# A change to a kernel

A Trainium2 kernel in raw Bass. Each change is traced through the code before it is run; then its result is given, and at the end why.

## The inputs

From the reference program:

~~~python
kernel_name = 'mk_vit_tower_d2_tok_img4096_r4_d197e6'
~~~

The reference program's inputs, by name, type and shape:

~~~text
x: float32 [32, 64, 64, 2]
L0_tok_A_abslog: float32 [64, 64]
L0_tok_A_phase: float32 [64, 64]
L0_attn_Wq: float32 [1024, 1024]
L0_attn_Wk: float32 [1024, 1024]
L0_attn_Wv: float32 [1024, 1024]
L0_attn_Wo: float32 [1024, 1024]
L0_ffn_w_idx: int32 [1024, 1024]
L0_ffn_absmax: float32 [16384]
L0_ffn_bias: float32 [1024]
L1_attn_W_in: float32 [4096, 1024]
L1_attn_conv_w: float32 [2048, 4]
L1_attn_conv_b: float32 [2048]
L1_attn_Wx: float32 [96, 2048]
L1_attn_dt_ln_w: float32 [64]
L1_attn_b_ln_w: float32 [16]
L1_attn_c_ln_w: float32 [16]
L1_attn_Wdt: float32 [2048, 64]
L1_attn_dt_bias: float32 [2048]
L1_attn_A: float32 [2048, 16]
L1_attn_D_param: float32 [2048]
L1_attn_W_out: float32 [1024, 2048]
L1_ffn_W_base: float32 [1024, 1024]
L1_ffn_b_base: float32 [1024]
L1_ffn_W_router: float32 [8, 1024]
L1_ffn_A: float32 [8, 16, 1024]
L1_ffn_B: float32 [8, 1024, 16]
~~~

## The kernel

This version passes the check below. Parts that the changes do not touch are left out, as marked.

~~~python
from contextlib import ExitStack
import numpy as np
import concourse.bass as bass
from concourse import mybir
F32 = mybir.dt.float32
F32R = mybir.dt.float32r
BF16 = mybir.dt.bfloat16
I32 = mybir.dt.int32
ALU = mybir.AluOpType
ACT = mybir.ActivationFunctionType
AXX = mybir.AxisListType.X
P = 128
NSEQ, S, E = 32, 64, 1024
NMODE = 64
KC = E // P
NB = 8
NBLK = NSEQ // NB
T = NB * S
DI = 2048
DC = DI // P
NST, RDT, TAPS = 16, 64, 4
PRM = RDT + 2 * NST
NEXP, RANK = 8, 16
LORA_SCALE = 2.0
PI = float(np.pi)
# ... lines 26 to 29 left out
QKV0, WO0, FFN0, WIN0, GATE0, WOUT0, LA0, LB0, BASE0, NSTRIP = 0, 24, 32, 40, 56, 72, 88, 89, 90, 98
RAW = 2
SPL = 4
AHEAD = 3
G = NST // 2
NQ = NST // 4
XT = T // P
RING = 3
CCOL = {}
def constants():
    cols, at = [], 0
    def put(name, a):
        nonlocal at
        a = np.asarray(a, np.float32).reshape(P, -1)
        CCOL[name] = (at, a.shape[1])
        at += a.shape[1]
        cols.append(a)
# ... lines 47 to 53 left out
    ang = np.tile(np.repeat(ang, 2, axis=0), (2, 1))
# ... lines 55 to 70 left out
    put("t32", np.tile(np.arange(32), (P, 1)))
    put("t32x32", np.tile(32 * np.arange(32), (P, 1)))
# ... lines 73 to 76 left out
    put("tie", np.tile(np.tile(np.arange(NEXP, 0, -1), T // P), (P, 1)))
    return np.concatenate(cols, 1)
CONST_ARRAY = constants()
NCONST = CONST_ARRAY.shape[1]
TURN_HI, TURN_LO = 6.28125, 2 * PI - 6.28125
PI_IN = 3.1415925
LN_EXP = "natural_log_exp_and_others"
ROUND = 12582912.0
TAB_SIN, TAB_A, TAB_E, TAB_STEPS = [8, 16, 24, 32], 47, 49, 75
def bf16_parts(x):
    parts, rest = [], np.float32(x)
    for _ in range(3):
        bits = int(rest.view(np.uint32))
        top = np.uint32((bits + 0x7FFF + ((bits >> 16) & 1)) & 0xFFFF0000).view(np.float32)
        parts.append(float(top))
        rest = np.float32(rest - top)
    assert float(rest) == 0.0
    return parts
def code_parts(code):
    return [(n, p) for n, p in enumerate(bf16_parts(code)) if p != 0.0]
CODES = [(i, c) for i, c in enumerate(NF4) if c != 0.0]
MASKS = 6
HALF = KC * P // 2
def strip_use(i0, jj, n):
    return i0 // n + jj * (4 // n)
class Own:
    def __init__(self, eng, sem, start=0):
        self.eng, self.sem, self.start, self.n = eng, sem, start, 0
    def link(self, ins):
        self.n += 1
        ins.then_inc(self.sem, 1)
        self.eng.wait_ge(self.sem, self.start + self.n)
def tower(nc, ins, out, nblk=NBLK, stop=9):
    with ExitStack() as ctx:
        def sem(name):
            return ctx.enter_context(nc.semaphore(name))
        def sb(name, shape, dt=F32, c=ctx):
            return c.enter_context(nc.sbuf_tensor("sb_" + name, shape, dt))
        h0 = nc.dram_tensor("h_after_tok", [NBLK, P, KC, T], F32, kind="Internal").ap()
        w_ffn = nc.dram_tensor("w_ffn_dequantized", [KC, P, KC * P], F32, kind="Internal").ap()
        gates = nc.dram_tensor("gates", [NBLK, DC, P, T], F32, kind="Internal").ap()
# ... lines 118 to 124 left out
        def C(name, a=0, n=None):
            c0, w = CCOL[name]
            return cst[:, c0 + a:c0 + (w if n is None else a + n)]
# ... lines 128 to 151 left out
        raw = sb("raw", [P, RAW, KC, P])
        wh = sb("wh", [P, SPL, KC, P], F32R)
        wl = sb("wl", [P, SPL, KC, P], F32R)
# ... lines 155 to 157 left out
            xh = sb("xh", [P, KC, T], F32R, c)
            xl = sb("xl", [P, KC, T], F32R, c)
# ... lines 160 to 201 left out
            du = sb("du", [P, T], F32, c)
            spt = sb("spt", [P, 2, T], F32, c)
            dlt = sb("dlt", [P, 2, T], F32, c)
# ... lines 205 to 209 left out
        psg = ctx.enter_context(nc.psum_tensor("psg", [P, 4, 512], F32))
        psx = ctx.enter_context(nc.psum_tensor("psx", [P, 4, 512], F32))
# ... lines 212 to 228 left out
        s_raw = [sem(f"s_raw{n}") for n in range(RAW)]
        s_wh, s_wl, s_strip = sem("s_wh"), sem("s_wl"), sem("s_strip")
        s_h = sem("s_h")
        s_out = sem("s_out")
        s_upd = sem("s_upd")
        s_mean, s_xc, s_sq, s_squ = sem("s_mean"), sem("s_xc"), sem("s_sq"), sem("s_squ")
        s_r0, s_xh, s_xl = sem("s_r0"), sem("s_xh"), sem("s_xl")
# ... lines 236 to 248 left out
        s_bt, s_dgB = sem("s_bt"), sem("s_dgB")
        s_tr, s_duT, s_ur = sem("s_tr"), sem("s_duT"), sem("s_ur")
        s_hst, s_hld = sem("s_hst"), sem("s_hld")
        s_part, s_fin = sem("s_part"), sem("s_fin")
        s_fx = sem("s_fx")
        s_settle = sem("s_settle")
        s_own = {n: sem(f"s_own_{n}") for n in ("norm", "soft", "conv", "scale", "prm", "sp", "y", "route")}
        s_dm, s_sp, s_sp1, s_sp2, s_dlt = sem("s_dm"), sem("s_sp"), sem("s_sp1"), sem("s_sp2"), sem("s_dlt")
# ... lines 257 to 262 left out
            "s_rout", "s_w16", "s_wTm", "s_wT", "s_hw", "s_hwh", "s_hwl"))
        s_rex = sem("s_rex")
        s_lora = sem("s_lora")
        CR_STRIP, CR_WL, CR_UPD, CR_CONV, CR_U, CR_GT = 1, 2, 4, 4, 2, 4
        CR_F, CR_MK = 2, 16
        CR_DM, CR_DLT, CR_SCAN, CR_Y = 2, 1, 2, 2
        block = ctx.enter_context(nc.Block())
        LNU = 4 * KC
        SCALES = 3 + 2 * KC
        def strip_done(b, i):
            return b * NSTRIP + i + 1 + CR_STRIP
        def settle(eng):
            eng.sem_inc(s_settle, 1)
        def loop(eng, n):
            settle(eng)
            return eng.Fori(0, n)
        def filter_tables_act(act):
            for t in range(4):
                act.wait_ge(s_tab, TAB_SIN[t])
                act.activation(tab[:, t, :, :], tab[:, t, :, :], ACT.Sin, bias=0.0).then_inc(s_tabA, 1)
            act.wait_ge(s_tab, TAB_A)
            act.activation(gco[:, 0:2, :], gco[:, 0:2, :], ACT.Sin).then_inc(s_tabA, 1)
            act.wait_ge(s_tab, TAB_E)
            act.activation(etab[:, :, :, :], etab[:, :, :, :], ACT.Exp).then_inc(s_tabA, 1)
            act.activation(gco[:, 2, :], mode[:, 0, :], ACT.Exp).then_inc(s_tabA, 1)
        @block.sync
        def _(sp):
# ... lines 290 to 299 left out
            def load_dq(m, q):
                sp.dma_start(dqi[:, q, :], ins["w_idx"][m, :, q * HALF:(q + 1) * HALF]).then_inc(s_dqi[q], 16)
                sp.dma_start(dqa[:, q, :], ins["absmax"][m, :, q * HALF:(q + 1) * HALF]).then_inc(s_dqi[q], 16)
            def store_dq(m, q):
                sp.wait_ge(s_dq, m * 2 + q + 1)
                sp.dma_start(w_ffn[m, :, q * HALF:(q + 1) * HALF], dqw[:, q, :]).then_inc(s_dqw[q], 16)
# ... lines 306 to 318 left out
            sp.wait_ge(s_h0, 16 * NBLK)
            def strips(b, i0, n4, src, s0):
                with loop(sp, n4) as jj:
                    for q in range(4):
                        i = i0 + q
                        sp.wait_ge(s_wl, b * NSTRIP + jj * 4 + (i - RAW) + 1 + CR_WL)
                        sp.dma_start(raw[:, i % RAW, :, :].rearrange("p k c -> p (k c)"), src[jj * 4 + (s0 + q)]
                                     ).then_inc(s_raw[i % RAW], 16)
            for b in range(nblk):
                if b == 0:
                    sp.dma_start(u[:, 0:KC, :], h0[0]).then_inc(s_h, 16)
                if stop >= 2:
                    strips(b, QKV0, 6, ins["w"], 0)
                    strips(b, WO0, 2, ins["w"], WO0)
                if stop >= 3:
                    strips(b, FFN0, 2, w_ffn, 0)
                if stop >= 4:
# ... lines 336 to 339 left out
                    for q in range(2):
                        sp.dma_start(wdt[:, q, :], ins["wdt"][q]).then_inc(s_wdt[q], 16)
                    strips(b, GATE0, 4, ins["w"], GATE0 - KC)
                    for i in range(WOUT0, WOUT0 + 4):
                        sp.wait_ge(s_wl, b * NSTRIP + i - RAW + 1 + CR_WL)
                        sp.dma_start(raw[:, i % RAW, :, :].rearrange("p k c -> p (k c)"), ins["w"][i - KC]
                                     ).then_inc(s_raw[i % RAW], 16)
                    for q in range(2):
                        sp.wait_ge(s_gst[q], b * (16 * (DC // 2)) + 16 * (DC // 2) + 16)
                        sp.wait_ge(s_bc[q], b * (NST // 2) + NST // 2)
                    settle(sp)
                    for m in range(DC):
# ... lines 352 to 355 left out
                        if m < DC - 2:
                            sp.wait_ge(s_dm, b * DC + m + 1 + CR_DM)
                            sp.dma_start(wdt[:, q, :], ins["wdt"][m + 2]).then_inc(s_wdt[q], 16)
                    sp.wait_ge(s_p, b * DC * G + DC * G)
                    settle(sp)
# ... lines 361 to 365 left out
                if stop >= 5:
                    for i in range(LA0, NSTRIP):
                        sp.wait_ge(s_wl, b * NSTRIP + i - RAW + 1 + CR_WL)
                        sp.dma_start(raw[:, i % RAW, :, :].rearrange("p k c -> p (k c)"), ins["w"][i - KC]
                                     ).then_inc(s_raw[i % RAW], 16)
                done = {1: 0, 2: 8, 3: 16, 4: 24, 5: 40}[min(stop, 5)]
                if stop >= 2:
                    sp.wait_ge(s_upd, b * 40 + done + CR_UPD)
                else:
                    sp.wait_ge(s_h, 16 * b + 16)
                sp.dma_start(out[b], h[:, :, :]).then_inc(s_out, 16)
            sp.wait_ge(s_out, nblk * 16 + 16)
        @block.gpsimd
        def _(pool):
            pool.sem_inc(s_out, 16)
            pool.wait_ge(s_tab, TAB_A)
            for n, (_, code) in enumerate(CODES):
                for part, value in code_parts(code):
                    ins_ = pool.tensor_scalar(dg[:, n, part, :], C("ident"), value, None, ALU.mult)
            ins_.then_inc(s_dg, 1)
            pool.wait_ge(s_tab, TAB_STEPS)
            with pool.Fori(0, S // 2) as jj:
                for q in range(2):
                    f = jj * 2 + q
                    pool.wait_ge(s_px, f + 1)
                    pool.tensor_tensor(kmul[:, q, :, :].rearrange("p k (a b) -> p (k a) b", a=4),
                                       tab[:, 3, bass.ds(f, 1), :].rearrange("p o a -> p (o a)").unsqueeze(2).to_broadcast([P, 32, 32]),
                                       tab[:, 1, bass.ds(f, 1), :].to_broadcast([P, 32, 32]), ALU.mult).then_inc(s_py, 1)
            def split(b, i0, jj=0):
                i = b * NSTRIP + jj * 4 + i0
                pool.wait_ge(s_wh, i + 1)
                pool.tensor_tensor(wl[:, i0 % SPL, :, :], raw[:, i0 % RAW, :, :],
                                   wh[:, i0 % SPL, :, :].bitcast(F32), ALU.subtract).then_inc(s_wl, 1)
            def splits(b, i0, i1):
                for i in range(i0, i1):
                    split(b, i)
            def split_loop(b, i0, n4):
                with loop(pool, n4) as jj:
                    for q in range(4):
                        split(b, i0 + q, jj)
            pool.wait_ge(s_h0, 16 * NBLK)
            pool.sem_inc(s_wl, CR_WL)
            for b in range(nblk):
# ... lines 409 to 413 left out
                if stop >= 4:
                    split_loop(b, WIN0, 8)
                    splits(b, WOUT0, WOUT0 + AHEAD)
                    for q in range(2):
                        pool.wait_ge(s_bc[q], b * (NST // 2) + NST // 2)
                        pool.wait_ge(s_gst[q], b * (16 * (DC // 2)) + 16 * (DC // 2) + 16)
                    settle(pool)
# ... lines 421 to 433 left out
        def _(act):
            A = act.activation
# ... lines 436 to 439 left out
            with act.Fori(0, KC) as jj:
                for q in range(2):
                    act.wait_ge(s_dqi[q], jj * 32 + 32)
                    act.wait_ge(s_mk, jj * 30 + q * 15 + 1)
                    A(dqf[:, q, :], dqi[:, q, :], ACT.Copy).then_inc(s_dqf, 1)
                    for c in range(4):
                        f = jj * 8 + q * 4 + c
                        act.wait_ge(s_filt, f + 1 + CR_F)
                        A(hT[:, :, :, bass.ds(f, 1)].rearrange("p k c o -> p k (c o)"),
                          psg[:, c % 2, 0:KC * NSEQ].rearrange("p (k c) -> p k c", k=KC), ACT.Copy).then_inc(s_hT, 1)
            def split(b, i0, jj=0):
                act.wait_ge(s_raw[i0 % RAW], 16 * (b * (NSTRIP // RAW) + strip_use(i0, jj, RAW) + 1))
                if i0 < 4:
                    act.wait_ge(s_strip, b * NSTRIP + CR_STRIP)
                else:
                    act.wait_ge(s_strip, strip_done(b, jj * 4 + (i0 - SPL)))
                A(wh[:, i0 % SPL, :, :], raw[:, i0 % RAW, :, :], ACT.Copy).then_inc(s_wh, 1)
            def norm(b, L):
                for k in range(KC):
                    act.wait_ge(s_xc, b * LNU + L * KC + k + 1)
                    if L == 0 and b >= 1:
                        act.wait_ge(s_strip, strip_done(b - 1, NSTRIP - 1))
                    A(xh[:, k, :], xc[:, k, :], ACT.Copy).then_inc(s_xh, 1)
                    if k >= 2:
                        act.wait_ge(s_squ, b * LNU + L * KC + k - 1)
                    A(sq[:, k % 2, :], xc[:, k, :], ACT.Square).then_inc(s_sq, 1)
                act.wait_ge(s_squ, b * LNU + L * KC + KC)
                own = Own(act, s_act, b * U_ACT + min(L, 3) + L // 3)
                own.link(A(tA[:, :], psx[:, 1, :], ACT.Ln, bias=C("eps_ln")))
                A(tB[:, :], tA[:, :], ACT.Exp, scale=-0.5).then_inc(s_r0, 1)
            U_ACT = 4 + 1
            act.wait_ge(s_h0, 16 * NBLK)
            for b in range(nblk):
# ... lines 473 to 517 left out
                if stop >= 4:
# ... lines 519 to 527 left out
                    def soft(m):
                        x = psg[:, 2, :]
                        dt_bias = conv[:, m, TAPS + 1:TAPS + 2]
                        at = b * 3 * DC + 3 * m
                        act.wait_ge(s_dlt, b * DC + m + CR_DLT)
                        act.wait_ge(s_dm, b * DC + m + 1 + CR_DM)
                        A(spt[:, 0, :], x, ACT.Abs, bias=dt_bias).then_inc(s_sp, 1)
                        A(dlt[:, m % 2, :], x, ACT.Relu, bias=dt_bias).then_inc(s_sp, 1)
                        act.wait_ge(s_sp, at + 2)
                        A(x, spt[:, 0, :], ACT.Exp, scale=-1.0).then_inc(s_sp, 1)
                        act.wait_ge(s_sp, at + 3)
                        A(spt[:, 1, :], x, ACT.Identity, bias=C("one")).then_inc(s_sp1, 1)
                        act.wait_ge(s_sp1, b * DC + m + 1)
                        A(spt[:, 0, :], spt[:, 1, :], ACT.Ln).then_inc(s_sp2, 1)
                    def transposed(m):
                        act.wait_ge(s_tr, b * DC + m + 1)
                        if m >= 2:
                            act.wait_ge(s_ur, b * DC * G + (m - 1) * G)
                        A(duT[:, m % 2, :], psg[:, 3, :], ACT.Copy).then_inc(s_duT, 1)
                    def diagonal(m):
                        act.wait_ge(s_y, b * DC + m - 1 + CR_Y)
                        A(dgD[:, m % 2, :], C("ident"), ACT.Copy, scale=conv[:, m, TAPS + 2:TAPS + 3]).then_inc(s_dgD, 1)
                    def parts(m):
                        act.wait_ge(s_acc, b * DC * NQ + m * NQ + NQ)
                        if m >= 1:
                            act.wait_ge(s_fin, b * DC + m)
                        for r in range(2):
                            ins_ = A(twin[:, r, :], psg[:, r, :], ACT.Copy)
                        ins_.then_inc(s_part, 1)
                    def decay(m, k):
                        act.wait_ge(s_dlt, b * DC + m + 1 + CR_DLT)
                        if m * NQ + k >= RING:
                            act.wait_ge(s_scan, b * DC * G + m * G + 2 * k + 2 - 2 * RING + CR_SCAN)
                        for n in range(4):
                            ins_ = A(dA[:, (m * NQ + k) % RING, :, n, 1:S], dlt[:, m % 2, :].rearrange("p (b s) -> p b s", b=NB)[:, :, 1:S],
                                     ACT.Exp, scale=a_sb[:, m * NST + 4 * k + n:m * NST + 4 * k + n + 1])
                        ins_.then_inc(s_dA, 1)
                    def prm_square():
                        act.wait_ge(s_prm, 2 * b + 1)
                        A(sq[0:PRM, 0, :], psx[0:PRM, 0, :], ACT.Square).then_inc(s_prms, 1)
                    def prm_root():
                        act.wait_ge(s_prm, 2 * b + 2)
                        own = Own(act, s_act, b * U_ACT + 3)
                        own.link(A(tA[0:PRM, :], psx[0:PRM, 1, :], ACT.Ln, bias=C("eps_rms")[0:PRM, :]))
                        A(tB[0:PRM, :], tA[0:PRM, :], ACT.Exp, scale=-0.5).then_inc(s_prmA, 1)
                    def prm_high():
                        act.wait_ge(s_xs, b + 1)
                        A(xsh[0:PRM, :], xs[0:PRM, :], ACT.Copy).then_inc(s_xsh, 1)
                    def spread_even(k):
                        act.wait_ge(s_hst, 16 * b + 16)
                        for n in (4 * k, 4 * k + 2):
                            act.wait_ge(s_bcm, b * NST + n + 1)
                            A((cb_lo, cb_hi)[n // 8][:, n // 4 % 2, :, n % 4, :],
                              psx[:, n % 4, :].rearrange("p (b s) -> p b s", b=NB), ACT.Copy).then_inc(s_bc[0], 1)
                    for m in range(DC):
# ... lines 583 to 589 left out
                        if m == 0:
                            A(pick[0:PRM, :, :], C("ident", RDT + NST, NST)[0:PRM, :].unsqueeze(2).to_broadcast([PRM, NST, P]),
                              ACT.Copy).then_inc(s_pick, 1)
                        if m == 1:
                            prm_square()
# ... lines 595 to 603 left out
                            soft(0)
                        if m == 9:
                            diagonal(0)
                        if m == 11:
                            transposed(0)
                    act.preload_act_table_set(LN_EXP)
                    act.wait_ge(s_z, b + 1)
                    decay(0, 0)
                    decay(0, 1)
                    for m in range(DC):
# ... lines 614 to 617 left out
                            parts(m - 1)
                        decay(m, 3)
                        if m < DC - 1:
                            diagonal(m + 1)
                            decay(m + 1, 0)
                            transposed(m + 1)
                            decay(m + 1, 1)
                    parts(DC - 1)
                    act.wait_ge(s_y, (b + 1) * DC + CR_Y)
                    for m in range(DC):
                        A(yh[:, m, :], u[:, m, :], ACT.Copy).then_inc(s_yh, 1)
                    if stop >= 5:
                        with loop(act, 4) as jj:
# ... lines 631 to 635 left out
                if stop >= 5:
# ... lines 637 to 640 left out
                    act.wait_ge(s_wTm, b + 1)
                    A(wT[:, :], psx[:, 1, :], ACT.Copy).then_inc(s_wT, 1)
                    act.wait_ge(s_hw, b + 1)
                    A(hwh[:, :], wT[:, :], ACT.Copy).then_inc(s_hwh, 1)
                    for i in range(BASE0 + 2, NSTRIP):
                        split(b, i)
        @block.tensor
        def _(pe):
# ... lines 649 to 668 left out
                        ins_.then_inc(s_filt, 1)
            def strip(b, i0, jj, bank, X, Xl, start=True, stop_=True, k0=0):
                pe.wait_ge(s_wl, b * NSTRIP + jj * 4 + i0 + 1 + CR_WL)
                s_ = i0 % SPL
                n = 0
                for w_, x_ in ((wh, X), (wl, X), (wh, Xl)):
                    for k in range(KC):
                        ins_ = mm(psg[:, bank, :], w_[:, s_, k, :], x_[:, k0 + k, :],
                                  start=start and n == 0, stop=stop_ and n == 3 * KC - 1)
                        n += 1
                return ins_.then_inc(s_strip, 1)
            def normed(b, L):
                return (lambda k: pe.wait_ge(s_xh, b * LNU + L * KC + k + 1),
                        lambda k: pe.wait_ge(s_xl, b * LNU + L * KC + k + 1))
            def stat(b, L, k):
                pe.wait_ge(s_sq, b * LNU + L * KC + k + 1)
                mm(psx[:, 1, :], C("mean"), sq[:, k % 2, :], start=(k == 0), stop=(k == KC - 1)).then_inc(s_squ, 1)
            def strip_pair(b, i0, jj, banks, X, Xl, ready, one_chunk=False, L=None):
                for s in range(2):
                    pe.wait_ge(s_wl, b * NSTRIP + jj * 4 + i0 + s + 1 + CR_WL)
                    for k in range(KC):
                        kk = k + (KC * s if one_chunk else 0)
                        if s == 0 or one_chunk:
                            ready[0](kk)
                        for n, w_ in enumerate((wh, wl)):
                            mm(psg[:, banks[s], :], w_[:, (i0 + s) % SPL, k, :], X[:, kk, :],
                               start=(k == 0 and n == 0 and not (one_chunk and s)), stop=False)
                        if s == 0 and L is not None:
                            stat(b, L, k)
                for s in range(2):
                    for k in range(KC):
                        kk = k + (KC * s if one_chunk else 0)
                        if s == 0 or one_chunk:
                            ready[1](kk)
                        ins_ = mm(psg[:, banks[s], :], wh[:, (i0 + s) % SPL, k, :], Xl[:, kk, :],
                                  start=False, stop=(k == KC - 1 and not (one_chunk and not s)))
                    ins_.then_inc(s_strip, 1)
            def first_mean(b):
                pe.wait_ge(s_h, 16 * b + 16)
                for k in range(KC):
                    ins_ = mm(psx[:, 0, :], C("mean"), u[:, k, :], start=(k == 0), stop=(k == KC - 1))
                ins_.then_inc(s_mean, 1)
            def norm(b, L):
                pe.wait_ge(s_hs, (3 * b + L) * (KC + 1))
                mm(psx[:, 0, :], C("mean"), hs[:, :], start=True, stop=True).then_inc(s_mean, 1)
            def upd(b, n):
                pe.wait_ge(s_upd, b * 40 + n + CR_UPD)
            def out_loop(b, i0, p, X, Xl, ready=None, L=None):
                for jj in range(2):
                    for q in range(4):
                        if ready and q < 2 and jj == 0:
                            if q == 0:
                                upd(b, 8 * p + 1 - 3)
                                strip_pair(b, i0, 0, (0, 1), X, Xl, ready, L=L)
                            continue
                        upd(b, 8 * p + jj * 4 + q - 3)
                        strip(b, i0 + q, jj, q, X, Xl)
            for b in range(nblk):
                if stop >= 2:
                    if b == 0:
                        first_mean(0)
                    for j in range(KC + 1):
                        if j < KC:
                            if j >= 1:
                                pe.wait_ge(s_qk, b * 16 + 2 * j - 1)
                                strip(b, 3 * j, 0, 0, xh, xl)
                            else:
                                strip_pair(b, 0, 0, (0, 1), xh, xl, normed(b, 0), L=0)
                        if j >= 1:
                            pe.wait_ge(s_prob, b * KC + j)
                            for t in range(4):
# ... lines 740 to 787 left out
                if stop >= 4:
# ... lines 789 to 796 left out
                    def tokens(a, i):
                        return a.rearrange("p (j t e) -> p j t e", j=2, e=2)[:, i // 2, :, i % 2]
                    def delta(m):
                        if m >= 1:
                            pe.wait_ge(s_dlt, b * DC + m + CR_DLT)
                        if m >= 3:
                            pe.wait_ge(s_y, b * DC + m - 2 + CR_Y)
                        pe.wait_ge(s_wdt[m % 2], 16 * (b * (DC // 2) + m // 2 + 1))
                        mm(psg[:, 2, :], wdt[:, m % 2, :], xs[0:RDT, :], start=True, stop=True).then_inc(s_dm, 1)
                    def transposes(m):
                        pe.wait_ge(s_dlt, b * DC + m + 1 + CR_DLT)
                        if m == 0:
                            pe.wait_ge(s_dgB, b + 1)
                        else:
                            pe.wait_ge(s_duT, b * DC + m)
                        for i in range(XT):
                            ins_ = pe.transpose(psg[:, 3, i * P:(i + 1) * P], tokens(du[:, :], i), C("ident"))
                        ins_.then_inc(s_tr, 1)
# ... lines 815 to 827 left out
                    def sums(m, k, half):
                        if half == 0:
                            if k == 0 and m >= 1:
                                pe.wait_ge(s_part, b * DC + m)
                            pe.wait_ge(s_p, b * DC * G + m * G + 2 * k + 2)
                            settle(pe)
# ... lines 834 to 840 left out
                            ins_.then_inc(s_acc, 1)
                    def finals(m, busy):
                        if busy:
                            pe.wait_ge(s_dlt, b * DC + m + 3 + CR_DLT)
                        pe.wait_ge(s_dgD, b * DC + m + 1)
                        mm(psg[:, 2, :], dgD[:, m % 2, :], u[:, m, :], start=True, stop=False)
                        pe.wait_ge(s_part, b * DC + m + 1)
                        for r in range(2):
                            ins_ = mm(psg[64 * r:64 * r + 64, 2, :], C("fold"), twin[:, r, :], start=False, stop=True)
                        ins_.then_inc(s_fin, 1)
                    def sums_due(step):
                        if step >= 0:
                            m, at = step // G, step % G
                            sums(m, at // 2, at % 2)
                    def prm_sums():
                        for m in range(DC):
                            pe.wait_ge(s_u, b * DC + m + 1 + CR_U)
                            ins_ = mm(psx[0:PRM, 0, :], wxT[:, m, :], u[:, m, :], start=(m == 0), stop=(m == DC - 1))
                        ins_.then_inc(s_prm, 1)
                    def prm_means():
                        pe.wait_ge(s_prms, b + 1)
                        mm(psx[0:PRM, 1, :], C("rms", 0, PRM)[0:PRM, :], sq[0:PRM, 0, :], start=True, stop=True).then_inc(s_prm, 1)
                    def b_columns():
                        pe.wait_ge(s_xsl, b + 1)
                        for i in range(XT):
                            ins_ = pe.transpose(psg[:, 3, i * PRM:(i + 1) * PRM], tokens(xs[0:PRM, :], i),
                                                C("ident", 0, PRM)[0:PRM, :])
                        ins_.then_inc(s_bt, 1)
                    def c_rows(k):
                        if k == 0:
                            pe.wait_ge(s_pick, b + 1)
                        for n in range(4 * k, 4 * k + 4):
                            if n >= 4:
                                pe.wait_ge(s_bc[n % 2], b * (NST // 2) + (n - 4) // 2 + 1)
                            mm(psx[:, n % 4, :], pick[0:PRM, n, :], xsh[0:PRM, :], start=True, stop=False)
                            mm(psx[:, n % 4, :], pick[0:PRM, n, :], xsl[0:PRM, :], start=False, stop=True).then_inc(s_bcm, 1)
# ... lines 877 to 897 left out
                    for m in range(DC):
                        for g in range(G):
# ... lines 900 to 903 left out
                            if g == G - 1 and m < DC - 2:
                                delta(m + 2)
                            sums_due(m * G + g - 3)
                            if g == 4 and m >= 1:
                                finals(m - 1, m < DC - 1)
                            if g == 5 and m < DC - 1:
                                transposes(m + 1)
                    for step in range(DC * G - 3, DC * G):
                        sums_due(step)
                    pe.wait_ge(s_y, b * DC + DC - 1 + CR_Y)
# ... lines 914 to 924 left out
                if stop >= 5:
                    norm(b, 3)
                    pe.wait_ge(s_wl, b * NSTRIP + LA0 + 1 + CR_WL)
                    for k in range(KC):
                        pe.wait_ge(s_xh, b * LNU + 3 * KC + k + 1)
                        for n, w_ in enumerate((wh, wl)):
                            mm(psg[:, 0, :], w_[:, LA0 % SPL, k, :], xh[:, k, :], start=(k == 0 and n == 0), stop=False)
                        stat(b, 3, k)
                    settle(pe)
                    for t in range(T // P):
# ... lines 935 to 937 left out
                    ins_.then_inc(s_rout, 1)
                    for k in range(KC):
                        pe.wait_ge(s_xl, b * LNU + 3 * KC + k + 1)
                        ins_ = mm(psg[:, 0, :], wh[:, LA0 % SPL, k, :], xl[:, k, :], start=False, stop=(k == KC - 1))
                    ins_.then_inc(s_strip, 1)
                    pe.wait_ge(s_rstd, b + 1)
                    for t in range(T // P):
# ... lines 945 to 950 left out
                    pe.wait_ge(s_hwl, b + 1)
                    pe.wait_ge(s_wl, b * NSTRIP + LB0 + 1 + CR_WL)
                    for m in range(KC):
                        if m >= 4:
                            upd(b, 24 + m - 3)
                        for n, (w_, x_) in enumerate(((wh, hwh), (wl, hwh), (wh, hwl))):
                            ins_ = mm(psg[:, (m + 1) % 4, :], w_[:, LB0 % SPL, m, :], x_[:, :], start=(n == 0), stop=(n == 2))
                        ins_.then_inc(s_lora if m < KC - 1 else s_strip, 1)
                    if b + 1 < nblk:
                        first_mean(b + 1)
# ... lines 961 to 964 left out
        def _(v):
# ... lines 966 to 987 left out
            def reduce_turns(dst, ang, tmp, cols):
                own.link(ts(tmp, ang, 1.0 / (2 * PI), C("phase", cols, 1), ALU.mult, ALU.add))
                own.link(ts(tmp, tmp, ROUND, None, ALU.add))
                own.link(ts(tmp, tmp, ROUND, None, ALU.subtract))
                own.link(stt(dst, tmp, -TURN_HI, ang, ALU.mult, ALU.add))
                own.link(stt(dst, tmp, -TURN_LO, dst, ALU.mult, ALU.add))
                own.link(ts(dst, dst, C("phase_rad", cols, 1), None, ALU.add))
                own.link(ts(dst, dst, PI_IN, -PI_IN, ALU.min, ALU.max))
# ... lines 996 to 1071 left out
            def newton(own, var, eps, r0, tmp, r):
                own.link(stt(tmp, var, eps, r0, ALU.add, ALU.mult))
                own.link(tt(tmp, tmp, r0, ALU.mult))
                own.link(ts(tmp, tmp, -0.5, 1.5, ALU.mult, ALU.add))
                own.link(tt(r, r0, tmp, ALU.mult))
            def centre(b, L, k):
                x = u if L == 0 else h
                tt(xc[:, k, :], x[:, k, :], psx[:, 0, :], ALU.subtract).then_inc(s_xc, 1)
            def norm(b, L):
                def low(k):
                    v.wait_ge(s_xh, b * LNU + L * KC + k + 1)
                    tt(xl[:, k, :], xc[:, k, :], xh[:, k, :].bitcast(F32), ALU.subtract).then_inc(s_xl, 1)
                if L == 0 and b >= 1:
                    for k in range(KC):
                        low(k)
                else:
                    v.wait_ge(s_mean, 4 * b + L + 1)
                    for k in range(KC):
                        centre(b, L, k)
                        if k >= 2:
                            low(k - 2)
                    low(KC - 2)
                    low(KC - 1)
                v.wait_ge(s_r0, 4 * b + L + 1)
                newton(Own(v, s_own["norm"], b * 16 + L * 4), psx[:, 1, :], C("eps_ln"), tB[:, :], tA[:, :], rstd[:, :])
                if L == 0:
                    r = rstd[:, :].rearrange("p (b s) -> p b s", b=NB)
                    own = Own(v, s_own["scale"], b * SCALES)
                    own.link(tt(rcos[:, :, :], over_b("cos"), r, ALU.mult))
                    own.link(tt(rsin[:, :, :], over_b("sin"), r, ALU.mult))
                if L == 3:
                    v.sem_inc(s_rstd, 1)
            def scaled(b, at, x):
                Own(v, s_own["scale"], b * SCALES + at).link(tt(x, x, rstd[:, :], ALU.mult))
            def hk(m):
                return h[:, m, :] if isinstance(m, int) else h[:, bass.ds(m, 1), :].rearrange("p o t -> p (o t)")
            def start_sum(b, L):
                settle(v)
                v.memset(hs[:, :], 0.0).then_inc(s_hs, 1)
            def add_to_sum(b, L, m):
                v.wait_ge(s_upd, b * 40 + (L - 1) * 8 + m + 1 + CR_UPD)
                v.wait_ge(s_hs, (3 * b + L - 1) * (KC + 1) + m + 1)
                tt(hs[:, :], hs[:, :], hk(m), ALU.add).then_inc(s_hs, 1)
# ... lines 1115 to 1135 left out
            def over_b(name, lo=0, hi=P):
                return C(name)[lo:hi, :].unsqueeze(1).to_broadcast([hi - lo, NB, S])
            for b in range(nblk):
# ... lines 1139 to 1196 left out
                if stop >= 4:
# ... lines 1198 to 1205 left out
                            def tap(k):
                                return conv[:, bass.ds(m, 1), k:k + 1].rearrange("p o t -> p (o t)")
# ... lines 1208 to 1216 left out
                    def soft_sum(m):
                        x = psg[:, 2, :]
                        own = Own(v, s_own["sp"], b * 3 * DC + m * 3)
                        v.wait_ge(s_sp1, b * DC + m + 1)
                        own.link(stt(x, spt[:, 1, :], 1.0, x, ALU.subtract, ALU.subtract))
                        own.link(tt(x, dlt[:, m % 2, :], x, ALU.subtract))
                    def drive_sum(m):
                        x = psg[:, 2, :]
                        own = Own(v, s_own["sp"], b * 3 * DC + m * 3 + 2)
                        v.wait_ge(s_sp2, b * DC + m + 1)
                        if m >= 1:
                            v.wait_ge(s_tr, b * DC + m)
                        own.link(tt(dlt[:, m % 2, :], spt[:, 0, :], x, ALU.add))
                        tt(du[:, :], dlt[:, m % 2, :], u[:, m, :], ALU.mult).then_inc(s_dlt, 1)
                    def gated(m):
                        v.wait_ge(s_fin, b * DC + m + 1)
                        v.wait_ge(s_gin[m % 2], 16 * (b * (DC // 2) + m // 2 + 1))
                        tt(u[:, m, :], psg[:, 2, :], gin[:, m % 2, :], ALU.mult).then_inc(s_y, 1)
                    def scan(m, g):
                        k, j = g // 2, g % 2
                        v.wait_ge(s_ur, b * DC * G + m * G + g + 1)
                        if j == 0:
                            v.wait_ge(s_dA, b * DC * NQ + m * NQ + k + 1)
                            if m * NQ + k >= RING:
                                v.wait_ge(s_acc, b * DC * NQ + m * NQ + k + 1 - RING)
                        x = (m * NQ + k) % RING
                        v.tensor_tensor_scan(wst[:, x, 4 * j:4 * j + 4, :, :].rearrange("p b n s -> p (b n s)"),
                                             dA[:, x, 4 * j:4 * j + 4, :, :].rearrange("p b n s -> p (b n s)"),
                                             psx[:, 2 * j:2 * j + 2, :].rearrange("p a t -> p (a t)"), 0.0,
                                             ALU.mult, ALU.add).then_inc(s_scan, 1)
                    def prm_norm():
                        v.wait_ge(s_prmA, b + 1)
                        own = Own(v, s_own["prm"], b * 4)
                        newton(own, psx[0:PRM, 1, :], C("eps_rms")[0:PRM, :], tB[0:PRM, :], tA[0:PRM, :], tB[0:PRM, :])
                        stt(xs[0:PRM, :], psx[0:PRM, 0, :], lnw[0:PRM, :], tB[0:PRM, :], ALU.mult, ALU.mult).then_inc(s_xs, 1)
                    def prm_low():
                        v.wait_ge(s_xsh, b + 1)
                        tt(xsl[0:PRM, :], xs[0:PRM, :], xsh[0:PRM, :].bitcast(F32), ALU.subtract).then_inc(s_xsl, 1)
                    def diagonals():
                        v.wait_ge(s_bt, b + 1)
                        for i in range(XT):
                            for e in range(2):
                                ins_ = tt(dgB[:, i, :, e, :, :],
                                          psg[:, 3, i * PRM + RDT:i * PRM + RDT + NST].rearrange("p (k n) -> p k n", n=4)
                                          .unsqueeze(3).to_broadcast([P, NQ, 4, 32]),
                                          C("token", 32 * e, 32).unsqueeze(1).unsqueeze(1).to_broadcast([P, NQ, 4, 32]), ALU.mult)
                        ins_.then_inc(s_dgB, 1)
                    def spread_odd(k):
                        v.wait_ge(s_hst, 16 * b + 16)
                        for n in (4 * k + 1, 4 * k + 3):
                            v.wait_ge(s_bcm, b * NST + n + 1)
                            v.tensor_copy((cb_lo, cb_hi)[n // 8][:, n // 4 % 2, :, n % 4, :],
                                          psx[:, n % 4, :].rearrange("p (b s) -> p b s", b=NB)).then_inc(s_bc[1], 1)
# ... lines 1270 to 1308 left out
                    def by_e(a):
                        return a.rearrange("p (t e) -> p t e", e=NEXP)
                    def spread(a):
                        return a.unsqueeze(2).to_broadcast([P, T // P, NEXP])
# ... lines 1313 to 1356 left out
def strips_of(wT):
    i, o = wT.shape
    a = wT.reshape(i // (KC * P), KC, P, o // P, P).transpose(3, 0, 2, 1, 4)
    return a.reshape(o // P, i // (KC * P), P, KC * P)
# ... lines 1361 to 1386 left out
def kernel(**inputs):
# ... lines 1388 to 1391 left out
    for name, a in laid_out(inputs).items():
        a = np.ascontiguousarray(a)
        arrays[f"in_{name}"] = a
        aps[name] = nc.dram_tensor(f"in_{name}", a.shape, mybir.dt.from_np(a.dtype), kind="ExternalInput").ap()
    out = nc.dram_tensor("out_0", (NBLK, P, KC, T), F32, kind="ExternalOutput").ap()
# ... lines 1397 to 1401 left out
~~~

## The check

Each version is built for the chip and then run in the instruction-level simulator with its race detector on. The run must end, and the outputs must be finite and agree with the reference within bounds. A version can fail by a data race, a semaphore race, a deadlock, NaN or inf, wrong values, a read of memory that it has not written, or a refusal by the build. The simulator fills memory that was never written with NaN and refuses most reads of bytes that still belong to an earlier tile. The race detector takes semaphore waits and drains, with what follows from them, as order. Queue order serves between TensorE's matmuls and transposes, except in the row-tile case below; on another engine it does not order a compute instruction's write after an earlier compute instruction's read, whatever the distance. It also counts as data races, when nothing orders them, two engines on one PSUM bank and 32-partition quadrant, reads included; two matmuls from different row tiles of one tiling mode into one bank and quadrant; and two Pool instructions in which different Q7 cores both read or both write the same 16 partitions, the cores being counted from each operand's start partition. A wait on an engine's compute instruction covers its earlier compute instructions. Most reads of SBUF or PSUM bytes last written under another tensor's name are refused, padding included.

## Change 1, to the kernel above

~~~diff
--- before.py
+++ after.py
@@ -249,7 +249,7 @@
         s_bt, s_dgB = sem("s_bt"), sem("s_dgB")
         s_tr, s_duT, s_ur = sem("s_tr"), sem("s_duT"), sem("s_ur")
         s_hst, s_hld = sem("s_hst"), sem("s_hld")
-        s_part, s_fin = sem("s_part"), sem("s_fin")
+        s_part, s_fin, s_dlc = sem("s_part"), sem("s_fin"), sem("s_dlc")
         s_fx = sem("s_fx")
         s_settle = sem("s_settle")
         s_own = {n: sem(f"s_own_{n}") for n in ("norm", "soft", "conv", "scale", "prm", "sp", "y", "route")}
@@ -263,6 +263,7 @@
             "s_rout", "s_w16", "s_wTm", "s_wT", "s_hw", "s_hwh", "s_hwl"))
         s_rex = sem("s_rex")
         s_lora = sem("s_lora")
+        s_xfree = sem("s_xfree")
         CR_STRIP, CR_WL, CR_UPD, CR_CONV, CR_U, CR_GT = 1, 2, 4, 4, 2, 4
         CR_F, CR_MK = 2, 16
         CR_DM, CR_DLT, CR_SCAN, CR_Y = 2, 1, 2, 2
@@ -271,6 +272,8 @@
         SCALES = 3 + 2 * KC
         def strip_done(b, i):
             return b * NSTRIP + i + 1 + CR_STRIP
+        def slot(b, i):
+            return (b * NSTRIP + i) % SPL
         def settle(eng):
             eng.sem_inc(s_settle, 1)
         def loop(eng, n):
@@ -324,11 +327,18 @@
                         sp.wait_ge(s_wl, b * NSTRIP + jj * 4 + (i - RAW) + 1 + CR_WL)
                         sp.dma_start(raw[:, i % RAW, :, :].rearrange("p k c -> p (k c)"), src[jj * 4 + (s0 + q)]
                                      ).then_inc(s_raw[i % RAW], 16)
+            def first_strips(b):
+                for i in range(4):
+                    sp.wait_ge(s_wl, b * NSTRIP + i - RAW + 1 + CR_WL)
+                    sp.dma_start(raw[:, i % RAW, :, :].rearrange("p k c -> p (k c)"), ins["w"][i]
+                                 ).then_inc(s_raw[i % RAW], 16)
             for b in range(nblk):
                 if b == 0:
                     sp.dma_start(u[:, 0:KC, :], h0[0]).then_inc(s_h, 16)
                 if stop >= 2:
-                    strips(b, QKV0, 6, ins["w"], 0)
+                    if b == 0:
+                        first_strips(0)
+                    strips(b, QKV0 + 4, 5, ins["w"], 4)
                     strips(b, WO0, 2, ins["w"], WO0)
                 if stop >= 3:
                     strips(b, FFN0, 2, w_ffn, 0)
@@ -368,6 +378,8 @@
                         sp.wait_ge(s_wl, b * NSTRIP + i - RAW + 1 + CR_WL)
                         sp.dma_start(raw[:, i % RAW, :, :].rearrange("p k c -> p (k c)"), ins["w"][i - KC]
                                      ).then_inc(s_raw[i % RAW], 16)
+                if b + 1 < nblk:
+                    first_strips(b + 1)
                 done = {1: 0, 2: 8, 3: 16, 4: 24, 5: 40}[min(stop, 5)]
                 if stop >= 2:
                     sp.wait_ge(s_upd, b * 40 + done + CR_UPD)
@@ -394,8 +406,8 @@
             def split(b, i0, jj=0):
                 i = b * NSTRIP + jj * 4 + i0
                 pool.wait_ge(s_wh, i + 1)
-                pool.tensor_tensor(wl[:, i0 % SPL, :, :], raw[:, i0 % RAW, :, :],
-                                   wh[:, i0 % SPL, :, :].bitcast(F32), ALU.subtract).then_inc(s_wl, 1)
+                pool.tensor_tensor(wl[:, slot(b, i0), :, :], raw[:, i0 % RAW, :, :],
+                                   wh[:, slot(b, i0), :, :].bitcast(F32), ALU.subtract).then_inc(s_wl, 1)
             def splits(b, i0, i1):
                 for i in range(i0, i1):
                     split(b, i)
@@ -449,16 +461,14 @@
                           psg[:, c % 2, 0:KC * NSEQ].rearrange("p (k c) -> p k c", k=KC), ACT.Copy).then_inc(s_hT, 1)
             def split(b, i0, jj=0):
                 act.wait_ge(s_raw[i0 % RAW], 16 * (b * (NSTRIP // RAW) + strip_use(i0, jj, RAW) + 1))
-                if i0 < 4:
-                    act.wait_ge(s_strip, b * NSTRIP + CR_STRIP)
-                else:
+                if b or i0 >= SPL:
                     act.wait_ge(s_strip, strip_done(b, jj * 4 + (i0 - SPL)))
-                A(wh[:, i0 % SPL, :, :], raw[:, i0 % RAW, :, :], ACT.Copy).then_inc(s_wh, 1)
+                A(wh[:, slot(b, i0), :, :], raw[:, i0 % RAW, :, :], ACT.Copy).then_inc(s_wh, 1)
             def norm(b, L):
                 for k in range(KC):
                     act.wait_ge(s_xc, b * LNU + L * KC + k + 1)
                     if L == 0 and b >= 1:
-                        act.wait_ge(s_strip, strip_done(b - 1, NSTRIP - 1))
+                        act.wait_ge(s_xfree, b)
                     A(xh[:, k, :], xc[:, k, :], ACT.Copy).then_inc(s_xh, 1)
                     if k >= 2:
                         act.wait_ge(s_squ, b * LNU + L * KC + k - 1)
@@ -539,6 +549,9 @@
                         A(spt[:, 1, :], x, ACT.Identity, bias=C("one")).then_inc(s_sp1, 1)
                         act.wait_ge(s_sp1, b * DC + m + 1)
                         A(spt[:, 0, :], spt[:, 1, :], ACT.Ln).then_inc(s_sp2, 1)
+                    def settled(m):
+                        act.wait_ge(s_dlt, b * DC + m + 1 + CR_DLT)
+                        A(dlt[:, m % 2, :], psg[:, 2, :], ACT.Copy).then_inc(s_dlc, 1)
                     def transposed(m):
                         act.wait_ge(s_tr, b * DC + m + 1)
                         if m >= 2:
@@ -555,7 +568,7 @@
                             ins_ = A(twin[:, r, :], psg[:, r, :], ACT.Copy)
                         ins_.then_inc(s_part, 1)
                     def decay(m, k):
-                        act.wait_ge(s_dlt, b * DC + m + 1 + CR_DLT)
+                        act.wait_ge(s_dlc, b * DC + m + 1)
                         if m * NQ + k >= RING:
                             act.wait_ge(s_scan, b * DC * G + m * G + 2 * k + 2 - 2 * RING + CR_SCAN)
                         for n in range(4):
@@ -604,6 +617,8 @@
                             soft(0)
                         if m == 9:
                             diagonal(0)
+                        if m == 10:
+                            settled(0)
                         if m == 11:
                             transposed(0)
                     act.preload_act_table_set(LN_EXP)
@@ -618,10 +633,11 @@
                             parts(m - 1)
                         decay(m, 3)
                         if m < DC - 1:
-                            diagonal(m + 1)
+                            settled(m + 1)
                             decay(m + 1, 0)
                             transposed(m + 1)
                             decay(m + 1, 1)
+                            diagonal(m + 1)
                     parts(DC - 1)
                     act.wait_ge(s_y, (b + 1) * DC + CR_Y)
                     for m in range(DC):
@@ -669,13 +685,15 @@
                         ins_.then_inc(s_filt, 1)
             def strip(b, i0, jj, bank, X, Xl, start=True, stop_=True, k0=0):
                 pe.wait_ge(s_wl, b * NSTRIP + jj * 4 + i0 + 1 + CR_WL)
-                s_ = i0 % SPL
+                s_ = slot(b, i0)
                 n = 0
                 for w_, x_ in ((wh, X), (wl, X), (wh, Xl)):
                     for k in range(KC):
                         ins_ = mm(psg[:, bank, :], w_[:, s_, k, :], x_[:, k0 + k, :],
                                   start=start and n == 0, stop=stop_ and n == 3 * KC - 1)
                         n += 1
+                        if n == 2 * KC and isinstance(jj, int) and i0 + 4 * jj == NSTRIP - 1:
+                            ins_.then_inc(s_xfree, 1)
                 return ins_.then_inc(s_strip, 1)
             def normed(b, L):
                 return (lambda k: pe.wait_ge(s_xh, b * LNU + L * KC + k + 1),
@@ -691,7 +709,7 @@
                         if s == 0 or one_chunk:
                             ready[0](kk)
                         for n, w_ in enumerate((wh, wl)):
-                            mm(psg[:, banks[s], :], w_[:, (i0 + s) % SPL, k, :], X[:, kk, :],
+                            mm(psg[:, banks[s], :], w_[:, slot(b, i0 + s), k, :], X[:, kk, :],
                                start=(k == 0 and n == 0 and not (one_chunk and s)), stop=False)
                         if s == 0 and L is not None:
                             stat(b, L, k)
@@ -700,7 +718,7 @@
                         kk = k + (KC * s if one_chunk else 0)
                         if s == 0 or one_chunk:
                             ready[1](kk)
-                        ins_ = mm(psg[:, banks[s], :], wh[:, (i0 + s) % SPL, k, :], Xl[:, kk, :],
+                        ins_ = mm(psg[:, banks[s], :], wh[:, slot(b, i0 + s), k, :], Xl[:, kk, :],
                                   start=False, stop=(k == KC - 1 and not (one_chunk and not s)))
                     ins_.then_inc(s_strip, 1)
             def first_mean(b):
@@ -798,7 +816,7 @@
                         return a.rearrange("p (j t e) -> p j t e", j=2, e=2)[:, i // 2, :, i % 2]
                     def delta(m):
                         if m >= 1:
-                            pe.wait_ge(s_dlt, b * DC + m + CR_DLT)
+                            pe.wait_ge(s_dlc, b * DC + m)
                         if m >= 3:
                             pe.wait_ge(s_y, b * DC + m - 2 + CR_Y)
                         pe.wait_ge(s_wdt[m % 2], 16 * (b * (DC // 2) + m // 2 + 1))
@@ -841,7 +859,7 @@
                             ins_.then_inc(s_acc, 1)
                     def finals(m, busy):
                         if busy:
-                            pe.wait_ge(s_dlt, b * DC + m + 3 + CR_DLT)
+                            pe.wait_ge(s_dlc, b * DC + m + 3)
                         pe.wait_ge(s_dgD, b * DC + m + 1)
                         mm(psg[:, 2, :], dgD[:, m % 2, :], u[:, m, :], start=True, stop=False)
                         pe.wait_ge(s_part, b * DC + m + 1)
@@ -904,10 +922,10 @@
                             if g == G - 1 and m < DC - 2:
                                 delta(m + 2)
                             sums_due(m * G + g - 3)
+                            if g == 4 and m < DC - 1:
+                                transposes(m + 1)
                             if g == 4 and m >= 1:
                                 finals(m - 1, m < DC - 1)
-                            if g == 5 and m < DC - 1:
-                                transposes(m + 1)
                     for step in range(DC * G - 3, DC * G):
                         sums_due(step)
                     pe.wait_ge(s_y, b * DC + DC - 1 + CR_Y)
@@ -928,7 +946,7 @@
                     for k in range(KC):
                         pe.wait_ge(s_xh, b * LNU + 3 * KC + k + 1)
                         for n, w_ in enumerate((wh, wl)):
-                            mm(psg[:, 0, :], w_[:, LA0 % SPL, k, :], xh[:, k, :], start=(k == 0 and n == 0), stop=False)
+                            mm(psg[:, 0, :], w_[:, slot(b, LA0), k, :], xh[:, k, :], start=(k == 0 and n == 0), stop=False)
                         stat(b, 3, k)
                     settle(pe)
                     for t in range(T // P):
@@ -938,7 +956,7 @@
                     ins_.then_inc(s_rout, 1)
                     for k in range(KC):
                         pe.wait_ge(s_xl, b * LNU + 3 * KC + k + 1)
-                        ins_ = mm(psg[:, 0, :], wh[:, LA0 % SPL, k, :], xl[:, k, :], start=False, stop=(k == KC - 1))
+                        ins_ = mm(psg[:, 0, :], wh[:, slot(b, LA0), k, :], xl[:, k, :], start=False, stop=(k == KC - 1))
                     ins_.then_inc(s_strip, 1)
                     pe.wait_ge(s_rstd, b + 1)
                     for t in range(T // P):
@@ -954,7 +972,7 @@
                         if m >= 4:
                             upd(b, 24 + m - 3)
                         for n, (w_, x_) in enumerate(((wh, hwh), (wl, hwh), (wh, hwl))):
-                            ins_ = mm(psg[:, (m + 1) % 4, :], w_[:, LB0 % SPL, m, :], x_[:, :], start=(n == 0), stop=(n == 2))
+                            ins_ = mm(psg[:, (m + 1) % 4, :], w_[:, slot(b, LB0), m, :], x_[:, :], start=(n == 0), stop=(n == 2))
                         ins_.then_inc(s_lora if m < KC - 1 else s_strip, 1)
                     if b + 1 < nblk:
                         first_mean(b + 1)
@@ -1226,8 +1244,8 @@
                         v.wait_ge(s_sp2, b * DC + m + 1)
                         if m >= 1:
                             v.wait_ge(s_tr, b * DC + m)
-                        own.link(tt(dlt[:, m % 2, :], spt[:, 0, :], x, ALU.add))
-                        tt(du[:, :], dlt[:, m % 2, :], u[:, m, :], ALU.mult).then_inc(s_dlt, 1)
+                        own.link(tt(x, spt[:, 0, :], x, ALU.add))
+                        tt(du[:, :], x, u[:, m, :], ALU.mult).then_inc(s_dlt, 1)
                     def gated(m):
                         v.wait_ge(s_fin, b * DC + m + 1)
                         v.wait_ge(s_gin[m % 2], 16 * (b * (DC // 2) + m // 2 + 1))
~~~

### Trace

1. The diff, in order.
- `s_dlc` and `s_xfree` are new semaphores, both without credit.
- `slot(b, i)` becomes the index into `wh` and `wl`; `raw` keeps `% RAW`.
- sync: `first_strips(b)` loads strips 0..3. Block b+1's four loads move ahead of the store of `out[b]`, and the QKV loop now starts at strip 4 with 5 trips.
- Act `split`: the first four strips now wait for the strip four earlier; for b = 0 the wait goes.
- Act `norm`: block b >= 1 waits `s_xfree` instead of the whole last strip.
- `settled(m)`: new Act copy of psg bank 2 into `dlt[m % 2]`, incrementing `s_dlc`.
- `decay`, `delta`, `finals` wait `s_dlc` instead of `s_dlt`.
- `diagonal(m + 1)` moves after `decay(m + 1, 1)`; `transposes(m + 1)` moves from g = 5 to g = 4, before `finals`.
- `strip`: `s_xfree` is attached to the 16th matmul of strip 97.
- V `drive_sum`: the sum goes into psg bank 2 instead of `dlt`; `du` reads it there.

2. Slots. 98 % 4 = 2, so block 1's strip 0 takes slot 2, whose last holder was block 0's strip 94. Act waits `strip_done(1, -4)` = 98 - 4 + 1 + 1 = 96, which is strip 94 done plus credit 1. Strip 3 takes slot 1, last held by 97, and waits 99. In loops `jj * 4` leaves the slot unchanged, so `slot(b, i0)` suffices. Pool writes `wl` after `s_wh`, hence after the same wait. PE reads in `strip`, `strip_pair`, LA0 and LB0 use the same function. In block 0, strips 0..3 are first users of `wh`, which is allocated in the outer `ctx`, and Act has waited `s_h0`. The dropped wait is not needed by a printed line.

3. `raw`. For b+1, i = 0 sync waits `s_wl` at 98(b+1) - 2 + 1 + 2, so strip 96 is split and raw slot 0 is free. Since 98 is even, parity holds. At i = 2 it waits for strip 0 of b+1. The remaining loop has `i0 = 4`, jj 0..4, strips 4..23, with source `jj * 4 + (4 + q)`. At most one load per `s_raw` semaphore is in flight: the earlier one was consumed by Act before Pool's split.

4. Does sync block the store of `out[b]` on something that itself needs that store? It needs Pool's splits of strips 0 and 1 of b+1, hence Act's splits and PE finishing strips 94 and 95 of block b. PE's `strip_pair` needs strip 0 before `stat`, and Act's `norm` stalls on `s_squ` at k = 2, so strip 0's split must precede that norm. For b >= 1 the centred `xc` is not produced in that `norm` (V's branch only runs `low`), so even a V stopped for `s_out` would not stop these splits. No cycle from the printed lines; the head of Act's block is left out.

5. `s_xfree`. `n == 2 * KC` comes after the wh and wl passes over X, the last reads of `xh`; the remaining 8 matmuls read `xl`. The Trainium skill's tensor engine page says matmuls complete in program order, so the increment covers them. `out_loop` passes an integer jj, and 90 + 3 + 4 = 97 matches once per block. Block b+1 waits for value b+1: consistent.

6. Is `xl` still protected? V's `low(k)` waits only `s_xh`, which no longer implies that strip 97 finished. Strip 97's result in bank 3 has to be added to `h` before `s_upd` reaches 40. Pool cannot read PSUM, and Act's printed block tail ends with splits, so the reader is V. It must have waited for strip 97 in block b, before V's `low` in block b+1. The updater itself is left out. For `tA` and `tB`, strip 97 starts only after `upd(b, 36)`, which V increments after norm 3's newton. `sq` is held by `s_squ`.

7. Banks 0 and 1 for the next `strip_pair` need updates 37 and 38. The old wait on strip 97 implied only `upd` 36, so that protection never came from the wait replaced here.

8. Softplus data path. Act `soft(m)` leaves Exp in bank 2; V's `soft_sum` rewrites bank 2 twice; `drive_sum` now does `tt(x, spt[:, 0, :], x, ALU.add)`, linked, then `du` from x and u. Each has one PSUM input, with fp32 output: legal. `s_dlt` rises on `du`, after both V reads. `settled(m)` waits m + 1 + CR_DLT, exactly `drive_sum(m)`. Then `decay` waits `s_dlc` for its own engine's write, so the read of `dlt` is ordered.

9. Could `settled(m)` or `soft(m)` overwrite `dlt[m % 2]` while `decay(m-2, 3)` reads it? Both are on Act, so queue order does not serve. `soft(m)` waits `s_dm` for `delta(m)`, which waits `s_dlc` at m, i.e. `settled(m-1)`, issued in Act trip m-2 after `decay(m-2, 3)`. A wait on it covers the earlier decay. For m = 5: delta(5) waits 5, settled(4), after decay(3,3). The write is ordered, more firmly than before.

10. Bank 2 sharing. After `settled(m+1)`, PE may run `finals(m-1)`: its wait is m-1+3 = m+2, exactly `settled(m+1)`. `gated(m-1)` follows `s_fin`; `delta(m+2)` waits `s_y` for `gated(m-1)`. Last busy trip m = 14: finals(13) waits 16, settled(15), which exists. Total `s_dlc` per block is 1 + 15 = 16, matching `b*DC`.

11. finals(14) has no busy wait; what orders it after `gated(13)` in bank 2? Formerly `diagonal(15)`, waiting for gated(13), stood before decay(15,0). Since scan(15,0) needs that decay, V had to have gated(13) ahead of scan(15,0), or the old version would have hung. V's order is unchanged. PE at m = 15, g = 4 first runs sums_due(15*8+1), waiting `s_p` for products of scan(15,0..1), hence after gated(13). Still ordered, though Pool's side of that chain is left out.

12. Cycles in trip m. PE at g = 4: transposes(m+1) waits drive_sum(m+1) and transposed(m). The former was already awaited there by the old finals; the latter lies in Act trip m-1. finals(m-1) waits settled(m+1). Act before it needs parts(m-1), whose sums ended at PE g = 2, and decay(m,3), which needs 8m+2 scans: scan(m,1). Both precede g = 4. Act then runs decay(m+1,0) (scan(m,3)), transposed(m+1) (PE issued before finals), decay(m+1,1) (scan(m,5)) and diagonal(m+1) (gated(m-1), after finals, whose inputs are all earlier). No circle. Middle trip m = 7: finals(6) needs settled(8), diagonal(6) of trip 5, parts(6) of trip 7, all earlier in Act.

13. Prologue. settled(0) sits at Act m = 10, transposed(0) at 11; transposed(0) already needed drive_sum(0) through `s_tr`. delta(1) now needs settled(0). Where PE issues delta(1) and V runs drive_sum(0) among the gate strips is left out. A delta(1) placed before PE's strip for m = 10 would hang, but no printed line shows it.

14. Bank 3: transposes(m+1) still waits transposed(m) through `s_duT`; `du` is rewritten only after `s_tr`. `dgD[(m+1) % 2]` is rewritten after gated(m-1), hence after finals(m-1).

15. Weighing: no fault follows from the printed lines. The riskiest new access is `settled`'s read of bank 2 and write of `dlt`, closed by `act.wait_ge(s_dlt, b * DC + m + 1 + CR_DLT)` before it and the `s_dlc` waits in `delta` and `finals` after it. The leftover risks are a prologue hang and the hidden update of the last strip. The forecast is a pass.

Verdict before the run: it passes the check (chance of passing: 77 in 100).

### Result

The version failed with a data race.

~~~text
PsumBankConflict: PSUM bank conflict (core 0): PE WRITE(psg) and the earlier DVE READ(psg) both use PSUM bank 0, partitions 0-31, and nothing orders them: the earlier instruction is DVE instruction #1125 and engine PE is only synchronized with DVE instructions through #1122.
Prior Instruction I-30300 : DVE TensorScalarPtr wait:S[s_own_scale]>=16 out=[dt.float32@sb_h_set+2048:[[4096, 128], [1, 512]]] in=[dt.float32@psg_set:[[2048, 128], [1, 512]], dt.float32@sb_bias_set+9:[[16, 128], [1, 1]], dt.float32@sb_h_set+2048:[[4096, 128], [1, 512]]] op0=AluOpType.add reverse0=False op1=AluOpType.add reverse1=False apply_transpose=False is_tensor_scalar_addr=False is_scalar_tensor_tensor=True is_tensor_tensor_scan=False negate_second_output=False  update:S[s_upd]++1
Current Instruction I-14564 :  PE Matmult wait:S[s_xh]>=33 out=[dt.float32@psg_set:[[2048, 128], [1, 512]]] in=[dt.float32r@sb_xh_set:[[4096, 128], [1, 512]], dt.float32r@sb_wh_set+2048:[[4096, 128], [1, 128]]] start_tensor_calc=True stop_tensor_calc=False tile_size=(128, 128) tile_position=(0, 0) 
~~~

## Trying a fix

PE's matmul waits `S[s_xh]>=33`, block 1's first, and reads `wh` at +2048, slot 2: it is `strip_pair` starting strip 0 in bank 0. The unordered DVE #1125 adds bank 0 into `h` at +2048, m = 4: update 37 of block 0. PE's last `s_upd` wait, before strip 97, covers update 36. Formerly sync waited for update 40 before loading block 1's strips, and `s_raw`, `s_wh` and `s_wl` carried that to PE. Placing `first_strips(b + 1)` before that wait cut the chain; step 7 missed it. Bank 1 needs update 38; banks 2 and 3, likely used by left-out strips, need 39 and 40. A repair must make PE wait for all 40; doing so at the pair keeps the early loads and splits.

~~~diff
--- before.py
+++ after.py
@@ -752,4 +752,6 @@
                                 strip(b, 3 * j, 0, 0, xh, xl)
                             else:
+                                if b >= 1:
+                                    upd(b, 0)
                                 strip_pair(b, 0, 0, (0, 1), xh, xl, normed(b, 0), L=0)
                         if j >= 1:
~~~

`upd(b, 0)` waits for b * 40 + CR_UPD, the previous block's 40 updates with the credit, so every reader of the four banks precedes block b's first matmul. Update 40 needs strip 97, which PE has already issued, so no circle is expected. `first_strips`, `slot` and `s_xfree` stay. The risk is another ordering that sync's old wait gave to Act or Pool, hidden behind this fault in left-out lines; block 0's softplus path has already run. Chance of passing: 85 in 100.

The patched version passed the check.

The run confirms that the lost wait on block 0's updates was the fault, and no second one showed; the patched version was not run on a chip. The patch cures it but adds more order than the pair needs. "A repair must make PE wait for all 40" is not so: the message names bank 0, and `strip_pair` needs updates 37 and 38. Updates 39 and 40 rest on a guess at left-out lines. What is given up is the overlap of the pair with those two updates. The later users of banks 2 and 3 are left out.

## Why change 1 failed

The rule that decides is in the check's text: two engines on one PSUM bank and quadrant need an order, reads included. The Trainium skill's PSUM page says that such an overlap raises an error and corrupts data, and a `start` matmul ahead of the read would destroy the sum. The chip is exposed whenever DVE lags. Before the change the store's wait in sync's queue protected these lines, since the next block's loads stood behind it.

The trace in hindsight. Step 7 went wrong. It named the right need, "the next `strip_pair` need updates 37 and 38", then closed it with "that protection never came from the wait replaced here". That looked only at Act's `s_strip` wait and assumed that some other order remained. Step 1 had recorded that the loads "move ahead of the store of `out[b]`", and step 4 tested this move for a deadlock alone. Neither asked which order the move took away.

Following `s_raw`, `s_wh` and `s_wl` from sync to `strip_pair` would have given 40 updates in the old version, against 36 from PE's own waits in the new one. Step 15 therefore ranked the wrong access as riskiest and had no ground for closing the bank reuse.

The slot and `s_dlc` counts agree with the printed code. Step 11 has a small slip that does no harm: `sums_due(15*8+1)` is the half-1 call, and the printed `s_p` wait stands under `if half == 0`, so PE made that wait one step earlier, at g = 3; its conclusion stands.

To carry over. When a prefetch is moved ahead of a wait on another queue, list everything that wait ordered through the load's semaphore chain, PSUM bank reuse included, and check that each of these pairs is still ordered by some other chain of waits.
